# A change to a kernel

A Trainium2 kernel in raw Bass. Each change is traced through the code before it is run; then its result is given, and at the end why.

## The inputs

From the reference program:

~~~python
kernel_name = 'mk_xattn_ffn_d1_seqx_r2_b9cb98'
~~~

The reference program's inputs, by name, type and shape:

~~~text
x: float32 [16, 512, 512]
ctx_1024: float32 [16, 120, 512]
L0_xattn_Wq: float32 [512, 512]
L0_xattn_Wk: float32 [512, 512]
L0_xattn_Wv: float32 [512, 512]
L0_xattn_Wo: float32 [512, 512]
L0_ffn_w_gate: float32 [1536, 512]
L0_ffn_w_up: float32 [1536, 512]
L0_ffn_w_down: float32 [512, 1536]
~~~

## The kernel

This version passes the check below. Parts that the changes do not touch are left out, as marked.

~~~python
import numpy as np
import concourse.bass as bass
from concourse import mybir
from contextlib import ExitStack
FP32 = mybir.dt.float32
FP16 = mybir.dt.float16
I16 = mybir.dt.int16
I32 = mybir.dt.int32
ALU = mybir.AluOpType
ACT = mybir.ActivationFunctionType
AX = mybir.AxisListType
B, S, D, NH, SK, F = 16, 512, 512, 16, 120, 1536
NO = F // 128
NU = 4 * B
NC = 3 * B
QMAX = 32767.0
QS = 4.0
MS = 64.0
SM_SCALE = 1.0 / (float(np.sqrt(32.0)) * QS * QS)
TOP = 16384.0
XS = 1024.0
# ... lines 22 to 30 stand in the diff
    first = sum(n for t, n in KV_STEPS.items() if t < s)
    return range(first, first + KV_STEPS.get(s, 0))
def rotations():
    out = []
    for s in range(-1, NU):
        if s >= 0:
            out.append(("q", s))
        out += [("k", i) for i in kv_at(s) if i % 8 < 4]
    return out
ROTS = rotations()
ROT = {what: n for n, what in enumerate(ROTS)}
def normal_at(s):
    b, c = divmod(s - 13, 4)
    return [4 * b + 2 * c, 4 * b + 2 * c + 1] if 0 <= b < B and c < 2 else []
def w_step(k):
    return 15 + 4 * k
def build(nc, x, ctxt, wq, wk, wv, wo, w_gate, w_up, w_down, cosq, sinq, cosk, sink, eye, out, scr):
    x1_d, g_d, gq_d, up_d, xt_d, wt_d, sr_d = scr
    stack = ExitStack()
    with stack:
        def sem(name):
            return stack.enter_context(nc.semaphore(name))
        def sems(name, n):
            return [sem(f"{name}{i}") for i in range(n)]
        def sbuf(st, name, shape, dt=FP32):
            return st.enter_context(nc.sbuf_tensor(name, shape, dt))
        def sbufs(st, name, n, shape, dt=FP32):
            return [sbuf(st, f"{name}{i}", shape, dt) for i in range(n)]
        PB = stack.enter_context(nc.psum_tensor("banks", [128, 8, 512], FP32))
        bank = [PB[:, i, :] for i in range(8)]
        BQ_, BO_, BP_, BS_ = bank[4], bank[5], bank[6], bank[7]
        id32 = sbuf(stack, "id32", [128, 128])
        amx = sbuf(stack, "amx", [128, 64])
        mv2 = sbuf(stack, "mv2", [128, 64, 2])
        rs2 = sbuf(stack, "rs2", [128, 64])
        gm = sbuf(stack, "gm", [128, 16])
        uns = sbuf(stack, "uns", [128, 32])
        mh = sbuf(stack, "mh", [128, 4])
        W0 = sbuf(stack, "W0", [128, 12288], FP16)
        XA = sbufs(stack, "XA", 2, [128, 4, 512])
        XC = sbuf(stack, "XC", [128, 2, 4, 512], FP16)
        XD = sbufs(stack, "XD", 2, [128, 2, 4, 512], FP16)
        WT0 = W0[:].rearrange("p (t a k o) -> p t a k o", t=NO, a=2, k=4)
        s_id = sem("s_id")
        s_const = sem("s_const")
        s_sel = sem("s_sel")
        s_tab = sem("s_tab")
        s_wld = sems("s_wld", 4)
        s_am = sem("s_am")
        s_at = sem("s_at")
        s_ar = sem("s_ar")
        s_ab = sem("s_ab")
        s_wsc = sem("s_wsc")
        s_whi = sem("s_whi")
# ... lines 85 to 105 left out
        s_vu = sem("s_vu")
# ... lines 107 to 209 left out
        amc = sbuf(st, "amc", [128, 9])
        amr = sbuf(st, "amr", [1, 9])
        cun = sbuf(st, "cun", [128, 4, 4])
        vmx = sbuf(st, "vmx", [128, 4])
        vun = sbuf(st, "vun", [128, 4])
        qsc = sbuf(st, "qsc", [128, 1])
        X, ST = XA[0], XA[1][:].rearrange("p j d -> p (j d)").bitcast(FP16).rearrange("p (a j d) -> p a j d", a=2, j=4)
# ... lines 217 to 263 left out
        ct_banks = PB[:, 0:4, :].rearrange("p j (k t) -> p (j k) t", t=128)[:, :, 0:SK]
        def kv_empty(e, i):
            if i % 8 < 4:
                e.wait_ge(s_qe, ROT["k", i] + 1)
            else:
                e.wait_ge(s_ve, 4 * (i // 8) + i % 8 - 3)
# ... lines 270 to 285 left out
        def sp_x_load(e, b):
            if b:
                e.wait_ge(s_xlo, 2 * b)
            e.dma_start(X[:], x1_rows(b)).then_inc(s_x, 16)
        def sp_x_turn(e, b):
            e.wait_ge(s_xlo, 2 * b + 2)
            if b == 1:
                e.wait_ge(s_wlo, 2)
            if b >= 2:
                e.wait_ge(s_q, 4 * (b - 2) + 4)
            e.dma_start_transpose(XD[b % 2][:].rearrange("p a j (k t) -> p (a j k) t", t=128),
                                  ST.rearrange("p a j d -> p (a j d)")).then_inc(s_xt, 16)
        def sp_recip(e, u):
            b, c = divmod(u, 4)
            e.wait_ge(s_rd, 16 * (b + 1))
            if u >= 2:
                e.wait_ge(s_an, u - 1)
            for g in range(4):
                e.dma_start(RB[u % 2][32 * g:32 * g + 32, :], sr_d[1 + b % 2, 4 * c + g:4 * c + g + 1, :].to_broadcast([32, 512])).then_inc(s_rb[u % 2], 16)
        def sp_attention(e):
            e.dma_start(id32[:], eye).then_inc(s_id, 16)
            sp_ctx_load(e, 0)
            e.dma_start(WLD[0], wk.rearrange("(k p) e -> p k e", p=128)).then_inc(s_wld[0], 16)
            sp_x_load(e, 0)
            for a, t in ((ck, cosk), (sk, sink)):
                e.dma_start(a[:], t).then_inc(s_tab, 16)
            e.dma_start(WLD[1], wq.rearrange("(k p) e -> p k e", p=128)).then_inc(s_wld[1], 16)
            for a, t in ((cq, cosq), (sq, sinq)):
                e.dma_start(a[:], t).then_inc(s_tab, 16)
            e.dma_start(WLD[2], wv.rearrange("(k p) e -> p k e", p=128)).then_inc(s_wld[2], 16)
            sp_ctx_load(e, 1)
            for n in range(4):
                sp_swap(e, n, 4 * SK)
            sp_x_load(e, 1)
            for s in range(NSTEP):
                b, c = divmod(s, 4)
                if c == 3 and 0 <= b - 2 < B:
                    e.wait_ge(s_rc, b - 1)
                    for g in range(4):
                        e.dma_start(sr_d[0, g:16:4, :], RC[32 * g:32 * g + 4, :]).then_inc(s_rg, 16)
                for u in normal_at(s + 1):
                    sp_recip(e, u)
                u = s - 14
                if 0 <= u < NU:
                    if u >= 2:
                        e.wait_ge(s_x1, u - 1)
                    else:
                        e.wait_ge(s_wlo, 4)
                    e.dma_start(XR[u % 2], x1_rows(u // 4)[:, u % 4, :]).then_inc(s_xr[u % 2], 16)
                u = s - 16
                if 0 <= u < NU:
                    e.wait_ge(s_x1, u + 1)
                    e.dma_start(x1_d[u // 4, :, u % 4, :], X1[u % 2]).then_inc(s_x1d[u % 2], 16)
                if c == 3 and 0 <= b - 2 < B:
                    e.wait_ge(s_rg, 64 * (b - 1))
                    e.dma_start(RG[:], sr_d[0].rearrange("r (e f) -> (r e) f", f=64)).then_inc(s_rl, 16)
                if s < NU:
                    sp_swap(e, ROT["q", s], 512)
# ... lines 344 to 357 stand in the diff
                    e.wait_ge(s_rr, 2 * (b - 1))
                    e.dma_start(sr_d[1 + b % 2].rearrange("r (e f) -> (r e) f", f=64), RG[:]).then_inc(s_rd, 16)
                if s == 2 or c == 1 and 2 <= b + 1 < B:
                    sp_x_turn(e, b + 1)
                if c == 2 and 2 <= b + 2 < B:
                    sp_x_load(e, b + 2)
                for k in range(12):
                    if w_step(k) == s:
                        if k == 0:
                            e.wait_ge(s_v, 16)
                        if k >= 2:
                            e.wait_ge(s_wl, k - 1)
                        e.dma_start(w_ld[k % 2], w_source(k)).then_inc(s_ld[k % 2], 16)
                    if w_step(k) + 3 == s:
                        e.wait_ge(s_wl, k + 1)
                        e.dma_start(w_home(k), w_hl).then_inc(s_ws, 16)
                if 62 <= s < 62 + NO:
                    t = s - 62
                    e.wait_ge(s_c1, 48)
                    e.wait_ge(s_ws, 16 * (t + 1))
                    e.dma_start_transpose(WT0[:, t, :, :, :].rearrange("p a k o -> p (a k) o"),
                                          wt_d[0, t].rearrange("o a i -> o (a i)")).then_inc(s_wt0, 16)
                if s == 64:
                    for i in range(2):
                        if i == 0:
                            e.wait_ge(s_xlo, 2 * B)
                        else:
                            e.wait_ge(s_xt, 16 * (B - 1))
                        e.wait_ge(s_x1d[0], 32 * (i + 1))
                        e.wait_ge(s_x1d[1], 32 * (i + 1))
                        e.dma_start(XA[i][:], x1_d[i]).then_inc(s_xl[i], 16)
        def pe_amax(e, n):
            if n == 0:
                e.wait_ge(s_id, 16)
            e.wait_ge(s_am, n + 1)
            e.transpose(PB[0:1, AMAX_BANK[n], 0:128], amc[:, n:n + 1], id32[:]).then_inc(s_at, 1)
        def pe_amax_all(e, n):
            if n == 0:
                e.wait_ge(s_const, NCONST)
            e.wait_ge(s_ar, n + 1)
            e.matmul(PB[:, AMAX_BANK[n], 128 + n:129 + n], ones[:], amr[0:1, n:n + 1], start=True, stop=True).then_inc(s_ab, 1)
        def pe_turn_ctx(e, g):
            e.wait_ge(s_cx, 16 * (g + 1))
            if g == 0:
                e.wait_ge(s_id, 16)
            else:
                e.wait_ge(s_xlo, 2)
            for j in range(4):
                for k in range(4):
                    t = e.transpose(PB[:, j, k * 128:k * 128 + SK], CX[0:SK, j, k * 128:(k + 1) * 128], id32[0:SK, 0:SK])
            t.then_inc(s_tp, 1)
        def pe_turn_x(e, h):
            e.wait_ge(s_ln, 2 * h + 2)
            if h == 0:
                e.wait_ge(s_clo, 1)
            for j in range(2 * h, 2 * h + 2):
                for k in range(4):
                    t = e.transpose(PB[:, j, k * 128:(k + 1) * 128], X[:, j, k * 128:(k + 1) * 128], id32[:])
            t.then_inc(s_tp, 1)
        def pe_kv(e, i, s=-1):
            g, r = divmod(i, 8)
            pk = bank[kv_bank(i)]
            if i >= 2:
                kv_empty(e, i - 2)
# ... lines 422 to 443 left out
        def pe_scores(e, u):
# ... lines 445 to 455 left out
            for g in range(4):
                e.matmul(PB[0:SK, g, :], KR[g0][32 * g:32 * g + 32, c, bb * SK:(bb + 1) * SK], QR[u % 8][32 * g:32 * g + 32, :],
                         start=True, stop=False)
            for g in range(4):
                t = e.matmul(PB[0:SK, g, :], selM[32 * g:32 * g + 32, c, :], MT[32 * g:32 * g + 32, :], start=False, stop=True)
# ... lines 461 to 466 left out
                e.wait_ge(s_qe, ROT["q", u - 1] + 1)
            if c == 0 and b:
                e.wait_ge(s_xt, 16 * b)
            for n, (a, xa) in enumerate(THREE):
                if u == 0 and n == 0:
                    e.wait_ge(s_whi, 2)
                    e.wait_ge(s_xhi, 2)
                elif u == 0:
                    e.wait_ge((s_xlo, s_wlo)[n - 1], 2)
                for k in range(4):
                    t = e.matmul(BQ_.rearrange("p (j t) -> p j t", j=4), WQ[:, a, k, c * 128:(c + 1) * 128],
                                 XT[b % 2][:, xa, :, k, :], start=(n == 0 and k == 0), stop=(n == 2 and k == 3))
            t.then_inc(s_q, 1)
        def pe_largest(e, u):
            b, c = divmod(u, 4)
            g0, bb = divmod(b, 4)
            e.wait_ge(s_radd, ROT["q", u] + 1)
            e.wait_ge(s_radd, ROT["k", 8 * g0 + c] + 1)
            if u >= 5:
                e.wait_ge(s_p, u - 4)
            elif u:
                e.wait_ge(s_mx, u)
            if u == 0:
                e.wait_ge(s_clo, 2)
            for j in range(4):
                for g in range(4):
                    t = e.matmul(PB[:, g, j * SK:(j + 1) * SK], QR[u % 8][32 * g:32 * g + 32, j * 128:(j + 1) * 128],
                                 KR[g0][32 * g:32 * g + 32, c, bb * SK:(bb + 1) * SK], start=True, stop=True)
            t.then_inc(s_sm, 1)
        def pe_turn_largest(e, b):
            e.wait_ge(s_qe, ROT["q", min(NU - 1, 4 * b + 6)] + 1)
            e.wait_ge(s_mx, 4 * b + 4)
            for j in range(4):
                t = e.transpose(BQ_[:, j * 128:(j + 1) * 128], MX[:, j, :, :].rearrange("p g r -> p (g r)"), id32[:])
            t.then_inc(s_mt, 1)
        def pe_output(e, u):
            b, j = divmod(u, 4)
            if u:
                e.wait_ge(s_x1, u)
            else:
                e.wait_ge(s_wlo, 4)
                e.wait_ge(s_vu, 3)
            if j == 0:
                e.wait_ge(s_alo, 4 * b + 4)
            n = 0
            for k in range(4):
                for wa, a in THREE:
                    t = e.matmul(BO_, AH[b % 2][:, a, k, j * 128:(j + 1) * 128], WO[:, wa, k, :],
                                 start=(n == 0), stop=(n == 11))
                    n += 1
            t.then_inc(s_o, 1)
        def pe_values(e, u):
            b, c = divmod(u, 4)
            e.wait_ge(s_p, u + 1)
# ... lines 521 to 529 stand in the diff
                h = 4 * c + g
                t = e.matmul(BP_[32 * g:32 * g + 32, :], V[0:SK, b, h * 32:h * 32 + 32], P[0:SK, g, :], start=True, stop=True)
            t.then_inc(s_pv, 1)
            if c == 0 and b >= 1:
                e.wait_ge(s_rc, b)
            for g in range(4):
                t = e.matmul(BS_[32 * g:32 * g + 32, :], zsel[0:SK, 3 - c:35 - c], P[0:SK, g, :], start=(c == 0), stop=(c == 3))
            t.then_inc(s_sum, 1)
        def pe_attention(e):
            pe_turn_ctx(e, 0)
            for n in (0, 1):
                pe_amax(e, n)
                pe_amax_all(e, n)
            for i in (0, 1, 2):
                pe_kv(e, i)
            pe_turn_x(e, 0)
            pe_amax(e, 2)
            pe_amax_all(e, 2)
            pe_turn_x(e, 1)
            pe_kv(e, 3)
# ... lines 550 to 570 stand in the diff
                if 0 <= s - 2 < NU:
                    pe_largest(e, s - 2)
                if amax is not None:
                    pe_amax_all(e, amax)
                if c == 2 and 0 <= b - 1 < B:
                    pe_turn_largest(e, b - 1)
                for i in kv[1:]:
                    pe_kv(e, i, s)
                if 0 <= s - 15 < NU:
                    pe_output(e, s - 15)
                if 0 <= s - 7 < NU:
                    pe_values(e, s - 7)
        def act_split(e, n):
            e.wait_ge(s_wsc, 2 * n + 2)
            if n == 3:
                e.wait_ge(s_k, 16)
            e.activation(wpart[n][:, 0, :, :], WLD[n], ACT.Copy, scale=wsc[:, n, 3:4]).then_inc(s_whi, 1)
        def act_ctx(e, g):
            e.wait_ge(s_cu, 4 * g + 2)
            if g < 2:
                e.wait_ge(s_tp, (1, 4)[g])
                if g:
                    e.wait_ge(s_wlo, 3)
                e.activation(ct_part(g, 0), ct_banks, ACT.Copy, scale=cun[:, g, 1:2]).then_inc(s_chi, 1)
                return
            if g == 2:
                e.wait_ge(s_const, NCONST)
            else:
                e.wait_ge(s_ct, 16)
            e.activation(CS[0:SK, 0, :, :], CX[0:SK], ACT.Copy, scale=cun[0:SK, g, 1:2]).then_inc(s_chi, 1)
        def act_rope_in(e, n):
            if n >= 4:
                before = n - 4 if n < 6 else n - 2
                e.wait_ge(s_rm1, before + 1)
                e.wait_ge(s_qw[n % 2], 32 * (before // 2 + 1))
        def act_kv(e, i):
            g, r = divmod(i, 8)
            if r < 4:
                n = ROT["k", i]
                e.wait_ge(s_k, 4 * g + r + 1)
                e.wait_ge(s_cu, 4 * g + 3)
                act_rope_in(e, n)
                e.activation(qe(n)[:, 0:4 * SK], bank[kv_bank(i)][:, 0:4 * SK], ACT.Copy, scale=cun[:, g, 2:3]).then_inc(s_qe, 1)
            else:
                e.wait_ge(s_v, 4 * g + r - 3)
                e.wait_ge(s_cu, 4 * g + 4)
                e.activation(V[0:SK, 4 * g + r - 4, :], bank[kv_bank(i)][0:SK, :], ACT.Copy, scale=cun[0:SK, g, 3:4]).then_inc(s_ve, 1)
        def act_normal(e, b):
            e.wait_ge(s_lnb, b + 1)
            for j in range(4):
                e.activation(X[:, j, :], X[:, j, :], ACT.Identity, bias=rs1[b % 2][:, 4 + j:5 + j],
                             scale=rs1[b % 2][:, j:j + 1]).then_inc(s_ln, 1)
        def act_x_high(e, b):
            if b == 0:
                for h in range(2):
                    e.wait_ge(s_tp, 2 + h)
                    e.activation(XD[0][:, 0, 2 * h:2 * h + 2, :], PB[:, 2 * h:2 * h + 2, :], ACT.Copy, scale=XS).then_inc(s_xhi, 1)
                return
            e.wait_ge(s_ln, 4 * b + 4)
            if b >= 2:
                e.wait_ge(s_xt, 16 * (b - 1))
            for h in range(2):
                e.activation(ST[:, 0, 2 * h:2 * h + 2, :], X[:, 2 * h:2 * h + 2, :], ACT.Copy, scale=XS).then_inc(s_xhi, 1)
        def act_attention(e):
            act_ctx(e, 0)
            act_split(e, 0)
            act_kv(e, 0)
            act_normal(e, 0)
            act_kv(e, 1)
            act_kv(e, 2)
            act_x_high(e, 0)
            act_split(e, 1)
            act_kv(e, 3)
            for s in range(NSTEP):
                b, c = divmod(s, 4)
                kv = list(kv_at(s))
                u = s - 7
                if 0 <= u < NU:
                    e.wait_ge(s_c1, u + 1)
                    if u:
                        e.wait_ge(s_sum, u)
                    else:
                        e.wait_ge(s_v, 8)
                    e.activation(P[0:SK], PB[0:SK, 0:4, :], ACT.Exp, scale=SM_SCALE).then_inc(s_p, 1)
                if s < NU:
                    n = ROT["q", s]
                    e.wait_ge(s_q, s + 1)
                    if s == 0:
# ... lines 659 to 667 stand in the diff
                for u in normal_at(s):
                    nb, nc_ = divmod(u, 4)
                    e.wait_ge(s_an, u + 1)
                    if nb >= 2:
                        e.wait_ge(s_o, 4 * (nb - 2) + 4)
                    elif u == 0:
                        e.wait_ge(s_v, 16)
                        e.wait_ge(s_ct, 32)
                    e.activation(AH[nb % 2][:, 0, nc_, :], A[:, u % 6, :], ACT.Copy).then_inc(s_ah, 1)
                if c == 2 and 0 <= b - 1 < B:
                    e.wait_ge(s_mt, b)
                    if b >= 2:
                        e.wait_ge(s_c1, 4 * (b - 2) + 4)
# ... lines 681 to 689 stand in the diff
                if s == 2 or c == 1 and 2 <= b + 1 < B:
                    act_x_high(e, b + 1)
                for k in range(12):
                    if w_step(k) + 2 == s:
                        e.wait_ge(s_wx, 2 * k + 2)
                        if k >= 1:
                            e.wait_ge(s_ws, 16 * k)
                        e.activation(w_hl[:, 0, :], w_ld[k % 2], ACT.Copy).then_inc(s_wh, 1)
                u = s - 7
                if 0 <= u < NU:
                    e.wait_ge(s_pv, u + 1)
                    if u >= 6:
                        e.wait_ge(s_alo, u - 5)
                    elif u == 0:
                        e.wait_ge(s_wlo, 1)
                    e.activation(A[:, u % 6, :], BP_, ACT.Copy).then_inc(s_a, 1)
                if c == 2 and 0 <= b - 2 < B:
                    e.wait_ge(s_sum, 4 * (b - 2) + 4)
                    if b >= 3:
                        e.wait_ge(s_rg, 64 * (b - 2))
                    e.activation(RC[:], BS_, ACT.Copy).then_inc(s_rc, 1)
        def dve_amax(e, n):
            e.wait_ge(s_at, n + 1)
            e.tensor_reduce(amr[0:1, n:n + 1], PB[0:1, AMAX_BANK[n], 0:128], AX.X, ALU.max).then_inc(s_ar, 1)
        def dve_ctx_max(e, g):
            e.wait_ge(s_cx, 16 * (g + 1))
            if g == 0:
                e.wait_ge(s_const, NCONST)
            n = AMAX.index(f"ctx{g}")
            e.tensor_reduce(amc[0:SK, n:n + 1], CX[0:SK], AX.XY, ALU.max, apply_absolute_value=True).then_inc(s_am, 1)
        def dve_ctx_unit(e, g):
            n = AMAX.index(f"ctx{g}")
            e.wait_ge(s_ab, n + 1)
            e.tensor_scalar(cun[:, g, 0:1], PB[:, AMAX_BANK[n], 128 + n:129 + n], 1.0 / TOP, 1e-30, ALU.mult, ALU.max).then_inc(s_cu, 1)
            e.wait_ge(s_cu, 4 * g + 1)
            e.reciprocal(cun[:, g, 1:2], cun[:, g, 0:1]).then_inc(s_cu, 1)
        def dve_ctx_low(e, g):
            e.wait_ge(s_chi, g + 1)
            e.wait_ge(s_cu, 4 * g + 2)
            if g < 2:
                e.scalar_tensor_tensor(ct_part(g, 1), ct_banks, cun[:, g, 1:2], ct_part(g, 0), ALU.mult, ALU.subtract).then_inc(s_clo, 1)
                return
            e.scalar_tensor_tensor(CS[0:SK, 1, :, :].rearrange("p j d -> p (j d)"), CX[0:SK].rearrange("p j d -> p (j d)"),
                                   cun[0:SK, g, 1:2], CS[0:SK, 0, :, :].rearrange("p j d -> p (j d)"),
                                   ALU.mult, ALU.subtract).then_inc(s_clo, 1)
        def dve_key_unit(e, g):
            e.wait_ge(s_wsc, 1)
            e.wait_ge(s_cu, 4 * g + 1)
            e.tensor_scalar(cun[:, g, 2:3], cun[:, g, 0:1], wsc[:, 0, 2:3], None, ALU.mult).then_inc(s_cu, 1)
        def dve_value_unit(e, g):
            e.wait_ge(s_wsc, 5)
            e.tensor_scalar(cun[:, g, 3:4], cun[:, g, 0:1], wsc[:, 2, 2:3], None, ALU.mult).then_inc(s_cu, 1)
        def dve_w_max(e, m):
            n = AMAX.index(("wk", "wq", "wv", "wo")[m])
            e.wait_ge(s_wld[m], 16)
            e.tensor_reduce(amc[:, n:n + 1], WLD[m], AX.XY, ALU.max, apply_absolute_value=True).then_inc(s_am, 1)
        def dve_w_unit_of(e, m):
            n = AMAX.index(("wk", "wq", "wv", "wo")[m])
            e.wait_ge(s_ab, n + 1)
            e.tensor_scalar(wsc[:, m, 2:3], PB[:, AMAX_BANK[n], 128 + n:129 + n], 1.0 / TOP, 1e-30, ALU.mult, ALU.max).then_inc(s_wsc, 1)
            e.wait_ge(s_wsc, 2 * m + 1)
            e.reciprocal(wsc[:, m, 3:4], wsc[:, m, 2:3]).then_inc(s_wsc, 1)
        def dve_w_low(e, m):
            e.wait_ge(s_whi, m + 1)
            e.scalar_tensor_tensor(wpart[m][:, 1, :, :].rearrange("p k e -> p (k e)"), WLD[m].rearrange("p k e -> p (k e)"),
                                   wsc[:, m, 3:4], wpart[m][:, 0, :, :].rearrange("p k e -> p (k e)"),
                                   ALU.mult, ALU.subtract).then_inc(s_wlo, 1)
        def dve_rope_add(e, n):
            what, i = ROTS[n]
            e.wait_ge(s_rm2, n + 1)
            if what == "q":
                e.tensor_tensor(QR[i % 8][:], QR[i % 8][:], QW[n % 2][:], ALU.add).then_inc(s_radd, 1)
            else:
                g, r = divmod(i, 8)
                e.tensor_tensor(KR[g][:, r, :], KR[g][:, r, :], QW[n % 2][:, 0:4 * SK], ALU.add).then_inc(s_radd, 1)
        def dve_x_stats(e, b):
# ... lines 766 to 768 left out
            for j in range(4):
                e.bn_stats(st1[b % 2][:, j, :], X[:, j, :]).then_inc(s_lst, 1)
# ... lines 771 to 779 left out
            e.scalar_tensor_tensor(q[:, 4:8], mv1[b % 2][:, :, 0], -1.0, q[:, 0:4], ALU.mult, ALU.mult).then_inc(s_lnb, 1)
        def dve_x_low(e, b):
            for h in range(2):
                e.wait_ge(s_xhi, 2 * b + h + 1)
                if b == 0:
                    e.scalar_tensor_tensor(XD[0][:, 1, 2 * h:2 * h + 2, :], PB[:, 2 * h:2 * h + 2, :], XS,
                                           XD[0][:, 0, 2 * h:2 * h + 2, :], ALU.mult, ALU.subtract).then_inc(s_xlo, 1)
                    continue
                e.scalar_tensor_tensor(ST[:, 1, 2 * h:2 * h + 2, :], X[:, 2 * h:2 * h + 2, :], XS, ST[:, 0, 2 * h:2 * h + 2, :],
                                       ALU.mult, ALU.subtract).then_inc(s_xlo, 1)
        def dve_v_max(e, g):
            e.wait_ge(s_ve, 4 * g + 4)
            e.tensor_reduce(vmx[0:SK, g:g + 1], V[0:SK, 4 * g:4 * g + 4, :], AX.XY, ALU.max, apply_absolute_value=True).then_inc(s_vmx, 1)
        def dve_w_scale(e, k, ld, s_, n, q):
            e.wait_ge(s_, n)
            if k >= 2:
                e.wait_ge(s_wx, 2 * k - 2)
            e.tensor_reduce(q[:, 0:16], v3(ld), AX.X, ALU.max, apply_absolute_value=True).then_inc(s_wv1, 1)
            e.wait_ge(s_wv1, k + 1)
            e.tensor_scalar(q[:, 16:32], q[:, 0:16], 1.0 / 7.0, 1e-12, ALU.mult, ALU.max).then_inc(s_wv2, 1)
            e.wait_ge(s_wv2, 6 * k + 1)
            e.tensor_reduce(q[:, 64:65], q[:, 16:32], AX.X, ALU.max).then_inc(s_wv2, 1)
            e.wait_ge(s_wv2, 6 * k + 2)
            e.tensor_scalar(uns[:, k:k + 1], q[:, 64:65], 1.0 / WTOP, None, ALU.mult).then_inc(s_wv2, 1)
            e.wait_ge(s_wv2, 6 * k + 3)
            e.reciprocal(q[:, 65:66], uns[:, k:k + 1]).then_inc(s_wv2, 1)
            e.wait_ge(s_wv2, 6 * k + 4)
            e.tensor_scalar(q[:, 48:64], q[:, 16:32], q[:, 65:66], None, ALU.mult).then_inc(s_wv2, 1)
            e.reciprocal(q[:, 32:48], q[:, 16:32]).then_inc(s_wv2, 1)
            e.wait_ge(s_wv2, 6 * k + 6)
        def dve_w_levels(e, k, ld, li, inv, scl):
            if k >= 1:
                e.wait_ge(s_wx, 2 * k)
            e.tensor_tensor(v3(li), v3(ld), bc(inv), ALU.mult).then_inc(s_wx, 1)
            e.wait_ge(s_wx, 2 * k + 1)
            e.tensor_tensor(v3(ld), v3(li), bc(scl), ALU.mult).then_inc(s_wx, 1)
        def dve_attention(e):
            e.wait_ge(s_id, 16)
            e.tensor_reduce(m4[:], id32[:].rearrange("p (g r) -> p r g", g=4)[:, 0:4, :], AX.X, ALU.max).then_inc(s_sel, 1)
            e.wait_ge(s_sel, 1)
            e.tensor_scalar(selM[:], m4[:].unsqueeze(2).to_broadcast([128, 4, SK]), -MS, None, ALU.mult).then_inc(s_sel, 1)
            dve_ctx_max(e, 0)
            dve_amax(e, 0)
            dve_ctx_unit(e, 0)
            dve_w_max(e, 0)
            dve_amax(e, 1)
            dve_w_unit_of(e, 0)
            dve_key_unit(e, 0)
            dve_ctx_low(e, 0)
            dve_w_low(e, 0)
            dve_x_stats(e, 0)
            dve_x_shift(e, 0)
            dve_w_max(e, 1)
            dve_amax(e, 2)
# ... lines 834 to 856 stand in the diff
                if 0 <= u < NU:
                    ob, j = divmod(u, 4)
                    e.wait_ge(s_o, u + 1)
                    e.wait_ge(s_xr[u % 2], 16 * (u // 2 + 1))
                    if u >= 2:
                        e.wait_ge(s_x1d[u % 2], 16 * (u // 2))
                        e.wait_ge(s_st2, 3 * (u - 2) + 3)
# ... lines 864 to 869 stand in the diff
                    dve_rope_add(e, ROT["q", s - 1])
                    for i in kv_at(s - 1):
                        if i % 8 < 4:
                            dve_rope_add(e, ROT["k", i])
                for u in normal_at(s):
                    e.wait_ge(s_rb[u % 2], 64 * (u // 2 + 1))
                    e.wait_ge(s_a, u + 1)
                    e.tensor_tensor(A[:, u % 6, :], A[:, u % 6, :], RB[u % 2][:], ALU.mult).then_inc(s_an, 1)
                u = s - 16
                if 0 <= u < NU:
                    ob, j = divmod(u, 4)
                    e.wait_ge(s_x1, u + 1)
                    if j == 0 and ob:
                        e.wait_ge(s_mv2, ob)
                    e.bn_stats(st2[:, j, :], X1[u % 2]).then_inc(s_st2, 1)
                    e.tensor_reduce(xmx[:, u:u + 1], X1[u % 2], AX.X, ALU.max).then_inc(s_st2, 1)
                    e.tensor_reduce(xmn[:, u:u + 1], X1[u % 2], AX.X, ALU.min).then_inc(s_st2, 1)
                    if j == 3:
                        e.wait_ge(s_st2, 3 * u + 1)
# ... lines 889 to 896 stand in the diff
                    e.wait_ge(s_sm, u + 1)
                    if u == 0:
                        e.wait_ge(s_const, NCONST)
                    if mc == 0 and mb:
# ... lines 901 to 930 stand in the diff
                    if b == 2:
                        e.wait_ge(s_vu, 2)
                    e.reciprocal(RG[:], RG[:]).then_inc(s_rr, 1)
                    e.wait_ge(s_rr, 2 * (b - 2) + 1)
                    e.tensor_scalar(RG[:], RG[:], vun[:, 1:2], None, ALU.mult).then_inc(s_rr, 1)
                if c == 0 and 2 <= b + 1 < B:
                    dve_x_shift(e, b + 1)
                if s == 2 or c == 1 and 2 <= b + 1 < B:
                    dve_x_low(e, b + 1)
                if c == 3 and 2 <= b + 2 < B:
                    dve_x_stats(e, b + 2)
                for k in range(12):
                    if w_step(k) + 1 == s:
                        q = w_sc[k % 2]
                        dve_w_scale(e, k, w_ld[k % 2], s_ld[k % 2], 16 * (k // 2 + 1), q)
                        dve_w_levels(e, k, w_ld[k % 2], w_li, q[:, 32:48], q[:, 48:64])
                if s in (68, 69):
                    dve_normal(e, s - 68)
            e.wait_ge(s_rs2, 2 * B)
            e.tensor_tensor(xmx[:], xmx[:], mv2[:, :, 0], ALU.subtract).then_inc(s_da, 1)
            e.tensor_tensor(xmn[:], mv2[:, :, 0], xmn[:], ALU.subtract).then_inc(s_da, 1)
            e.wait_ge(s_da, 2)
            e.tensor_tensor(xmx[:], xmx[:], xmn[:], ALU.max).then_inc(s_da, 1)
            e.wait_ge(s_da, 3)
            e.tensor_tensor(amx[:], xmx[:], rs2[:], ALU.mult).then_inc(s_da, 1)
            e.wait_ge(s_da, 4)
            e.tensor_reduce(gm[:, 14:15], amx[:], AX.X, ALU.max).then_inc(s_g, 1)
            e.wait_ge(s_ga, 1)
            e.tensor_scalar(gm[:, 0:1], gm[:, 15:16], 1.0 / QMAX, 1e-12, ALU.mult, ALU.max).then_inc(s_g, 1)
            e.wait_ge(s_g, 2)
            e.reciprocal(gm[:, 1:2], gm[:, 0:1]).then_inc(s_g, 1)
            e.wait_ge(s_x1d[0], 16 * (NU // 2))
            e.wait_ge(s_x1d[1], 16 * (NU // 2))
            e.tensor_scalar(uns[:, 0:12], uns[:, 0:12], gm[:, 0:1], None, ALU.mult).then_inc(s_g, 1)
        def pool_rope_cosine(e, n):
            what, i = ROTS[n]
            if what == "q":
                v, to, cc = (lambda a: a[:]), QR[i % 8][:], cq[:]
            else:
                v = lambda a: a[:, 0:4 * SK].rearrange("p (b s) -> p b s", b=4)
                to = KR[i // 8][:, i % 8, :].rearrange("p (b s) -> p b s", b=4)
                cc = ck[:].unsqueeze(1).to_broadcast([128, 4, SK])
            e.wait_ge(s_qe, n + 1)
            if n == 0:
                e.wait_ge(s_tab, 64)
            if what == "q" and i >= 8:
                e.wait_ge(s_c1, i - 7)
            e.tensor_tensor(to, v(qe(n)), cc, ALU.mult).then_inc(s_rm1, 1)
        def pool_rope_sine(e, n):
            what, i = ROTS[n]
            if what == "q":
                v, ss = (lambda a: a[:]), sq[:]
            else:
# ... lines 984 to 994 left out
        def pool_attention(e):
            e.memset(amc[:], 0.0).then_inc(s_const, 1)
            e.memset(ones[:], 1.0).then_inc(s_const, 1)
            e.memset(mh[:], -0.5).then_inc(s_const, 1)
            e.memset(vmx[:], 0.0).then_inc(s_const, 1)
# ... lines 1000 to 1177 left out
        def dve_job(e, t):
# ... lines 1179 to 1184 left out
            elif k is None:
                q = dsc[:, m, :]
                e.wait_ge(s_jld[t % 3], n)
                e.tensor_reduce(q[:, 0:16], v3(j_ld[t % 3]), AX.X, ALU.max, apply_absolute_value=True).then_inc(s_ds, 1)
# ... lines 1189 to 1192 left out
                if m == ND - 1:
                    e.wait_ge(s_ds, 3 * ND)
                    e.tensor_reduce(gm[:, 12:13], dsc[:, :, 16:32], AX.XY, ALU.max).then_inc(s_dun, 1)
# ... lines 1196 to 1206 left out
        def dve_gate(e):
            e.wait_ge(s_g, 4)
            dve_levels(e, 0)
            for i in range(B):
                if i + 1 < B:
                    dve_levels(e, i + 1)
                for m in range(3 * i, 3 * i + 3):
                    e.wait_ge(s_ev, 4 * m + 4)
                    e.tensor_reduce(amx[:, m:m + 1], flat(OB[m % 3][:]), AX.X, ALU.max, apply_absolute_value=True).then_inc(s_gr, 1)
# ... lines 1216 to 1220 left out
            e.tensor_reduce(gm[:, 14:15], amx[:, 0:NC], AX.X, ALU.max).then_inc(s_g, 1)
# ... lines 1222 to 1317 left out
        def dve_gated(e, m):
# ... lines 1319 to 1324 left out
            e.tensor_reduce(amg[:, m:m + 1], GS[m % 2][:], AX.X, ALU.max, apply_absolute_value=True).then_inc(s_gsm, 1)
        def dve_up(e):
            for i in range(B):
                for ot in range(NO):
# ... lines 1329 to 1335 left out
                    if r == 3 and m < NC - 1:
                        e.wait_ge(s_ev, 4 * n + 4)
                        e.tensor_reduce(amu[:, m:m + 1], flat(ob[:]), AX.X, ALU.max, apply_absolute_value=True).then_inc(s_ur, 1)
                        e.wait_ge(s_pr, m + 1)
                        e.tensor_reduce(amf[:, 4 * m:4 * m + 4], PR[:], AX.X, ALU.max, apply_absolute_value=True).then_inc(s_prm, 1)
                    if m == NC - 1:
                        e.wait_ge(s_ev, 4 * n + r + 1)
                        e.tensor_reduce(amu[:, m + r:m + r + 1], ob[:, r, :], AX.X, ALU.max, apply_absolute_value=True).then_inc(s_ur, 1)
# ... lines 1344 to 1347 left out
                        e.tensor_reduce(amf[:, 4 * m + r:4 * m + r + 1], PR[:, r, :], AX.X, ALU.max, apply_absolute_value=True).then_inc(s_prm, 1)
            e.wait_ge(s_gsm, NC)
            e.tensor_reduce(amf[:, 193:194], amg[:], AX.X, ALU.max).then_inc(s_g, 1)
            e.wait_ge(s_ur, NC + 3)
            e.tensor_reduce(amf[:, 192:193], amu[:, 0:NC + 3], AX.X, ALU.max).then_inc(s_g, 1)
# ... lines 1353 to 1425 left out
        def look_dve(e, m, w=2048):
# ... lines 1427 to 1435 left out
            e.tensor_reduce(amx[:, m:m + 1], GSc[:, 0:w], AX.X, ALU.max, apply_absolute_value=True).then_inc(s_lv, 1)
# ... lines 1437 to 1563 left out
        def dve_down(e):
# ... lines 1565 to 1568 left out
            e.tensor_reduce(ux[:, 192:193], ux[:, 0:192], AX.X, ALU.max).then_inc(s_cand, 1)
# ... lines 1570 to 1577 left out
            e.tensor_reduce(ms[:, 0:3], um[:], AX.X, ALU.add).then_inc(s_cand, 1)
# ... lines 1579 to 1581 left out
            e.tensor_reduce(uc[:, 0, :], ux[:, 0:192].rearrange("p (c r) -> p c r", r=4), AX.X, ALU.max).then_inc(s_cand, 1)
# ... lines 1583 to 1586 left out
            e.tensor_reduce(ms[:, 3:6], uc[:, 1, :].rearrange("p (a b) -> p a b", a=3), AX.X, ALU.add).then_inc(s_cand, 1)
# ... lines 1588 to 1593 left out
            e.tensor_reduce(gm[:, 14:15], amx[:, 0:NC], AX.X, ALU.max).then_inc(s_g, 1)
# ... lines 1595 to 1686 left out
~~~

## The check

Each version is built for the chip and then run in the instruction-level simulator with its race detector on. The run must end, and the outputs must be finite and agree with the reference within bounds. A version can fail by a data race, a semaphore race, a deadlock, NaN or inf, wrong values, a read of memory that it has not written, or a refusal by the build. The simulator fills memory that was never written with NaN and refuses most reads of bytes that still belong to an earlier tile.

## Change 1, to the kernel above

~~~diff
--- before.py
+++ after.py
@@ -22,9 +22,9 @@
 WTOP = 2340.0
 THREE = ((0, 0), (0, 1), (1, 0))
 NSTEP = NU + 16
-KV_STEPS = {-1: 4, 1: 3, 2: 4, 3: 3, 4: 3, 5: 3, 6: 3, 7: 3, 8: 3, 9: 3}
-AMAX = ("ctx0", "wk", "wq", "wv", "ctx1", "ctx2", "ctx3", "wo", "v")
-AMAX_BANK = (7, 7, 7, 7, 7, 7, 7, 5, 5)
+KV_STEPS = {-1: 4, 2: 2, 3: 3, 4: 3, 5: 4, 6: 3, 7: 4, 8: 4, 9: 5}
+AMAX = ("ctx0", "wk", "wq", "wv", "ctx1", "ctx2", "ctx3", "v", "wo")
+AMAX_BANK = (7, 7, 7, 7, 6, 7, 7, 5, 5)
 NW, ND, NJ = 36, 12, 36
 NCONST = 8
 def kv_at(s):
@@ -344,14 +344,14 @@
                 for i in kv_at(s):
                     if i % 8 < 4:
                         sp_swap(e, ROT["k", i], 4 * SK)
-                if s == 1:
+                if s == 2:
                     sp_ctx_load(e, 2)
-                if s == 3:
+                if s == 4:
                     sp_ctx_turn(e, 2)
                     sp_ctx_load(e, 3)
                 if s == 6:
                     sp_ctx_turn(e, 3)
-                if s == 8:
+                if s == 9:
                     e.wait_ge(s_v, 12)
                     e.dma_start(WLD[3], wo.rearrange("(k p) e -> p k e", p=128)).then_inc(s_wld[3], 16)
                 if c == 3 and 0 <= b - 2 < B:
@@ -521,9 +521,9 @@
             if u:
                 e.wait_ge(s_a, u)
             else:
-                kv_empty(e, 25)
+                kv_empty(e, 21)
             if u in (1, 2):
-                kv_empty(e, (27, 31)[u - 1])
+                kv_empty(e, (25, 31)[u - 1])
             if c == 0:
                 e.wait_ge(s_ve, b + 1)
             for g in range(4):
@@ -550,21 +550,23 @@
             for s in range(NSTEP):
                 b, c = divmod(s, 4)
                 kv = list(kv_at(s))
-                amax = {2: 5, 5: 6, 10: 7, 11: 8}.get(s)
+                amax = {4: 5, 6: 6, 11: 7, 12: 8}.get(s)
                 if 0 <= s - 7 < NU:
                     pe_scores(e, s - 7)
                 if s < NU:
                     pe_queries(e, s)
-                if s == 0:
-                    pe_amax(e, 3)
-                    pe_amax_all(e, 3)
                 if s == 1:
                     pe_turn_ctx(e, 1)
-                    pe_amax(e, 4)
-                    pe_amax_all(e, 4)
+                    kv_empty(e, 3)
+                    for n in (3, 4):
+                        pe_amax(e, n)
+                    for n in (3, 4):
+                        pe_amax_all(e, n)
                 if amax is not None:
                     if amax == 7:
                         kv_empty(e, 31)
+                    if amax == 8:
+                        e.wait_ge(s_vu, 2)
                     pe_amax(e, amax)
                 for i in kv[:1]:
                     pe_kv(e, i, s)
@@ -659,9 +661,8 @@
                         e.wait_ge(s_qsc, 1)
                     act_rope_in(e, n)
                     e.activation(QE[n % 2][:], BQ_, ACT.Copy, scale=qsc[:]).then_inc(s_qe, 1)
-                if s == 0:
+                if s == 1:
                     act_split(e, 2)
-                if s == 1:
                     act_ctx(e, 1)
                 for i in kv[:1]:
                     act_kv(e, i)
@@ -681,9 +682,9 @@
                     e.activation(MT[:], BQ_, ACT.Copy, scale=1.0 / MS).then_inc(s_mte, 1)
                 for i in kv[1:]:
                     act_kv(e, i)
-                if s in (2, 5):
-                    act_ctx(e, {2: 2, 5: 3}[s])
-                if s == 10:
+                if s in (4, 6):
+                    act_ctx(e, {4: 2, 6: 3}[s])
+                if s == 12:
                     act_split(e, 3)
                 if s == 1 or c == 0 and 2 <= b + 1 < B:
                     act_normal(e, b + 1)
@@ -834,23 +835,20 @@
             dve_w_unit_of(e, 1)
             e.wait_ge(s_wsc, 3)
             e.tensor_scalar(qsc[:], wsc[:, 1, 2:3], 1.0 / XS, None, ALU.mult).then_inc(s_qsc, 1)
-            dve_rope_add(e, 0)
             dve_x_low(e, 0)
             dve_w_low(e, 1)
+            dve_w_max(e, 2)
+            dve_rope_add(e, 0)
             dve_rope_add(e, 1)
-            dve_w_max(e, 2)
+            dve_ctx_max(e, 1)
             dve_amax(e, 3)
+            dve_amax(e, 4)
             dve_w_unit_of(e, 2)
             dve_value_unit(e, 0)
-            dve_rope_add(e, 2)
-            dve_ctx_max(e, 1)
-            dve_amax(e, 4)
             dve_ctx_unit(e, 1)
             dve_key_unit(e, 1)
             dve_value_unit(e, 1)
-            dve_w_low(e, 2)
-            dve_ctx_low(e, 1)
-            dve_rope_add(e, 3)
+            dve_rope_add(e, 2)
             for s in range(NSTEP):
                 b, c = divmod(s, 4)
                 u = s - 16
@@ -864,6 +862,8 @@
                     e.scalar_tensor_tensor(X1[u % 2], BO_, vun[:, 2:3], XR[u % 2], ALU.mult, ALU.add).then_inc(s_x1, 1)
                 if s == 0:
                     dve_x_stats(e, 1)
+                    dve_w_low(e, 2)
+                    dve_rope_add(e, 3)
                 if s == 1:
                     dve_x_shift(e, 1)
                 if 1 <= s <= NU:
@@ -889,8 +889,8 @@
                         for i in range(4):
                             t = e.bn_aggr(mv2[:, 4 * ob + i, :], st2[:, i, :])
                         t.then_inc(s_mv2, 1)
-                if s in (2, 5, 10, 11):
-                    dve_amax(e, {2: 5, 5: 6, 10: 7, 11: 8}[s])
+                if s in (4, 6, 11, 12):
+                    dve_amax(e, {4: 5, 6: 6, 11: 7, 12: 8}[s])
                 u = s - 2
                 if 0 <= u < NU:
                     mb, mc = divmod(u, 4)
@@ -901,30 +901,33 @@
                         e.wait_ge(s_mt, mb)
                     e.tensor_reduce(MX[:, :, :, mc].rearrange("p j g -> p g j"),
                                     PB[:, 0:4, 0:4 * SK].rearrange("p g (j s) -> p g j s", j=4), AX.X, ALU.max).then_inc(s_mx, 1)
-                if s in (1, 4):
-                    dve_ctx_max(e, {1: 2, 4: 3}[s])
-                if s in (2, 5):
-                    g = {2: 2, 5: 3}[s]
+                if s == 1:
+                    dve_ctx_low(e, 1)
+                if s in (3, 5):
+                    dve_ctx_max(e, {3: 2, 5: 3}[s])
+                if s in (4, 6):
+                    g = {4: 2, 6: 3}[s]
                     dve_ctx_unit(e, g)
                     dve_key_unit(e, g)
                     dve_value_unit(e, g)
                     dve_ctx_low(e, g)
-                if s in (3, 5, 8):
-                    dve_v_max(e, {3: 0, 5: 1, 8: 2}[s])
-                if s == 9:
-                    dve_w_max(e, 3)
+                if s in (4, 6, 9):
+                    dve_v_max(e, {4: 0, 6: 1, 9: 2}[s])
                 if s == 10:
-                    dve_w_unit_of(e, 3)
                     dve_v_max(e, 3)
                     e.wait_ge(s_vmx, 4)
-                    e.tensor_reduce(amc[:, 8:9], vmx[:], AX.X, ALU.max).then_inc(s_am, 1)
+                    e.tensor_reduce(amc[:, 7:8], vmx[:], AX.X, ALU.max).then_inc(s_am, 1)
                 if s == 11:
-                    e.wait_ge(s_ab, 9)
-                    e.tensor_scalar(vun[:, 0:1], PB[:, AMAX_BANK[8], 136:137], 1.0 / TOP, 1e-30, ALU.mult, ALU.max).then_inc(s_vu, 1)
+                    dve_w_max(e, 3)
+                    e.wait_ge(s_ab, 8)
+                    e.tensor_scalar(vun[:, 0:1], PB[:, AMAX_BANK[7], 135:136], 1.0 / TOP, 1e-30, ALU.mult, ALU.max).then_inc(s_vu, 1)
                     e.wait_ge(s_vu, 1)
                     e.reciprocal(vun[:, 1:2], vun[:, 0:1]).then_inc(s_vu, 1)
+                if s == 12:
+                    dve_w_unit_of(e, 3)
                     e.wait_ge(s_wsc, 7)
                     e.tensor_scalar(vun[:, 2:3], vun[:, 0:1], wsc[:, 3, 2:3], None, ALU.mult).then_inc(s_vu, 1)
+                if s == 13:
                     dve_w_low(e, 3)
                 if c == 3 and 0 <= b - 2 < B:
                     e.wait_ge(s_rl, 16 * (b - 1))
~~~

### Trace

1. Hunks in order.
- Constants: `KV_STEPS` redistributes the 32 projections. `AMAX` swaps "wo" and "v". `AMAX_BANK[4]` becomes 6.
- SP: ctx load 2 moves to s=2, turn 2 and load 3 to s=4, and the `wo` load to s=9.
- `pe_values`: `kv_empty` becomes 21, 25, 31 (bank 6).
- PE loop: amax 3 and 4 are paired at s=1. amax 5..8 move to s=4, 6, 11, 12, with a new `s_vu` wait.
- ACT: split 2 and ctx 1 at s=1, ctx 2/3 at s=4/6, split 3 at s=12.
- DVE prologue: reordered. `dve_w_low(2)`, `dve_rope_add(3)` go to s=0.
- DVE loop: amax, ctx max/unit/low, v_max, w_max(3), `vun` and w_low(3) are moved.

2. `KV_STEPS` sums to 4+2+3+3+4+3+4+4+5 = 32. The trips are s=2: 4,5; s=3: 6-8; s=4: 9-11; s=5: 12-15; s=6: 16-18; s=7: 19-22; s=8: 23-26; s=9: 27-31. Rotations 0..3 are k0..k3, then q0=4, q1=5, q2=6, q3=7, k8=8, q4=9, k9..k11=10..12, q5=13, q6=14, k16..k18=15..17. The special case `n - 4 if n < 6` still covers exactly q0 and q1.

3. Do the `s_am` counts match the columns? DVE order is ctx0, wk, wq, wv (4), ctx1 (5), ctx2 at s=3 (6), ctx3 at s=5 (7), v at s=10 into `amc[:, 7:8]` (8), wo at s=11 into column 8 (9). The v result is read at `135:136` = 128+7 after `s_ab` 8. `dve_w_unit_of(e, 3)` takes n=8 and waits for 9. All agree.

4. Does the prologue deadlock? DVE stops at `dve_amax(e, 3)` until PE reaches s=1. PE queries(0) needs `s_xlo` 2 and `s_wlo` 2, both already issued by DVE. Queries(1) needs `s_qe` 5, which is ACT q0. That needs rotation 0 swapped and `s_qsc` 1. `pe_turn_ctx(1)` needs `s_cx` 32. `kv_empty(e, 3)` is `s_qe >= 4`. `pe_amax` 3 and 4 need `s_am` 4 and 5, both before `dve_amax(e, 3)` in DVE order. The all-matmuls then need `s_ar` 4 and 5. No cycle appears.

5. DVE s=0 runs `dve_w_low(e, 2)`, waiting for `s_whi` 3 from ACT at s=1. ACT needs `s_q` 2, rotation 1's swap and `s_wsc` 6, all available. `act_ctx(e, 1)` then waits for `s_wlo` 3, given by that DVE low. DVE s=1 `dve_ctx_low(e, 1)` follows with `s_chi` 2. The chain goes one way. Does late `dve_rope_add(e, 3)` block something? Rotation 5 needs its window free, which the s=0 add gives. `s_radd` order remains 0,1,2,3,4.

6. Banks 6 and 7 at s=1. The Trainium skill's PSUM page makes two engines on one bank and quadrant a collision, even at different columns. While DVE reads bank 7 for n=3, PE may transpose n=4 into bank 6. `pe_amax_all(3)` writes bank 7 after `s_ar` 4, while DVE reads bank 6. `pe_amax_all(4)` writes bank 6 after `s_ar` 5, while DVE reads bank 7 after `s_ab` 4. They are disjoint.
Who next writes bank 6? `kv_bank` is left out; the odd numbers in `pe_values` fit odd projections on bank 6. That makes it kv 5 at s=2, in `kv[1:]`, after `pe_largest(0)`. That call waits for `s_clo` 2, which DVE gives after `dve_ctx_unit(e, 1)` read bank 6. The read is protected.

7. Bank 7 later: `pe_amax(5)` needs `s_am` 6, behind unit_of(2)'s read on the strict FIFO DVE, with its `s_wsc` wait. `pe_amax(6)` needs `s_am` 7, behind ctx_unit(2). The read for n=6 now happens at s=6, and the sum matmul writes `BS_` at s=7. `pe_values(0)` waits for `s_p` 1. ACT's exp(0) comes after `act_ctx(3)`, which waited for `s_cu` 14, the reciprocal after that read. Closed by `e.wait_ge(s_cu, 4 * g + 2)`.

8. Bank 5: `pe_amax(7)` follows `kv_empty(31)` (`s_ve` 16), so projection 30 is copied out. `pe_amax(8)` follows `s_vu` 2, after DVE read column 135. `pe_output(0)` at s=15 waits for `s_vu` 3 and `s_wlo` 4. No overlap.

9. Bank 6 against `pe_values`: the last odd projection before values 0, 1, 2 is 21, 25, 31, equal to the new waits. Kv 23 at s=8 must follow ACT's copy of `BP_`. That wait would be in the omitted lines 422-443, and `pe_kv` takes `s`, but the line is not printed. The earlier schedule put 27 at s=8 and 29, 31 at s=9 under the same need.

10. Middle trip s=4. ACT's k11 (rotation 12) waits for rotation 10's swap. Assuming the omitted swap waits for its window two rotations back, that is rotation 8's add, made by DVE early in s=4. Then ACT reaches ctx 2, and DVE's `dve_ctx_low(e, 2)` completes before `dve_x_shift(2)`. ACT's ctx 2 precedes `act_normal(2)`, so neither waits on the other in a ring. SP may stay on swap 12 until DVE s=5, where rotation 10 is added before `dve_ctx_max(3)` needs load 3. It resolves.

11. s=6: k18 (17) needs swap 15, hence add 13, made at the start of DVE s=6. `act_ctx(3)` needs `s_ct` 16, SP's s=4 turn. k16 at PE needs the same turn. Turn 3 is issued at s=6 and kv 24 comes at s=8. `dve_x_stats(3)` at s=7 follows the adds that free SP. No cycle.

12. Value maxima: group 0 ends with kv 7 at s=3 (max at s=4), group 1 with 15 at s=5 (s=6), group 2 with 23 at s=8 (s=9), group 3 with 31 at s=9 (s=10). The `wo` load waits for `s_v` 12, reached by kv 23 at s=8; its max at s=11 waits for `s_wld`.

13. s=11 to 13: DVE gives `s_vu` 2 before the `b == 2` reciprocal needs it. PE s=12 amax 8 needs `s_am` 9 from s=11. DVE units at s=12 give `s_wsc` 8. ACT split 3 at s=12 precedes its `act_normal(4)`, and `dve_w_low(e, 3)` runs at s=13. SP's residual load at s=14 waits for `s_wlo` 4. This closes for ordering.

14. Does the later `dve_w_low(3)` expose `WLD[3]`? Formerly it preceded `s_rr`, hence `RB` loads at s=12 and `AH` writes at s=13. Now it follows `s_an` 1 and 2. If `RB` or `AH[0]` shared bytes with `WLD[3]`, nothing printed would order them. The allocations are in omitted lines. `XR`, the other early user of this kind, has its explicit `s_wlo` 4 wait. The question stays open without evidence of an overlap.

15. Weighing: counts, indices, bank handovers and the cross-engine chains all close on printed lines. The open points are kv 23 against `BP_` and the unseen placement of `RB` and `AH` relative to `WLD[3]`. The riskiest new access is amax 4 in bank 6, closed by `kv_empty(e, 3)` before it and by `s_clo` 2 before kv 5. The forecast is a pass, with a data race as the main alternative.

Verdict before the run: it passes the check (chance of passing: 74 in 100).

### Result

The version passed the check.

## Why change 1 passed

A near version failed with a data race:

~~~text
PsumBankConflict: PSUM bank conflict (core 0): PE WRITE(banks) and the earlier DVE READ(banks) both use PSUM bank 5, partitions 0-31, and nothing orders them: the earlier instruction is DVE instruction #135 and engine PE is only synchronized with DVE instructions through #134.
[cut]
~~~

From that version to this one:

~~~diff
--- before.py
+++ after.py
@@ -566,4 +566,6 @@
                     if amax == 7:
                         kv_empty(e, 31)
+                    if amax == 8:
+                        e.wait_ge(s_vu, 2)
                     pe_amax(e, amax)
                 for i in kv[:1]:
~~~

The place most easily broken is bank 5 around the value maximum. `AMAX_BANK[7]` and `AMAX_BANK[8]` are both 5. At s=11 the DVE runs `dve_w_max(e, 3)`, whose increment takes `s_am` to 9. Only afterwards does it read column 135 of bank 5 into `vun[:, 0:1]`. `pe_amax(e, 8)` at s=12 transposes into the same bank, and its own wait, `e.wait_ge(s_am, n + 1)`, is met by the earlier instruction.

The near version lacks only `if amax == 8: e.wait_ge(s_vu, 2)`. Its message has PE writing bank 5, partitions 0-31, synchronized with the DVE through #134 while the read is #135. Likely #134 is the `wo` maximum and #135 the `vun` read. The added wait closes this: `s_vu` reaches 2 with the reciprocal, which itself waits for the read's `s_vu` 1.

The earlier passing order did not need the wait. There `dve_w_unit_of(e, 3)` read bank 5 before the DVE issued the reduction that gave `s_am` 9.

The rule is the Trainium skill's PSUM page: two engines on one bank and quadrant collide even at different columns. The checker's message applies the same rule. Whether the unordered pair would overlap in time on a chip was not run.

The trace in hindsight. Step 8 decided it: "`pe_amax(8)` follows `s_vu` 2, after DVE read column 135", exactly the pair in the near version's message. The last step nevertheless named amax 4 in bank 6 as the riskiest access.

Recounted: 32 projections, rotations 0 to 17, `s_ve` 16 for projection 31, `s_cu` 14 for context 3, `s_v` 12 at kv 23.

Steps 6 and 9 rested on the unprinted `kv_bank` and on omitted lines of `pe_kv`, and step 10 on the unprinted swap. The pass settles for the checker the doubts over kv 23 against `BP_` and over `WLD[3]` against `RB` and `AH`: no race was reported. It does not show their addresses or what a chip would do.

To carry over. When two reductions that share a PSUM bank swap places, check that the semaphore releasing the second PE write is raised after the DVE's read of the first result, not by an earlier DVE instruction.
